# A change to a kernel

A Trainium2 kernel in raw Bass. Each change is traced through the code before it is run; then its result is given, and at the end why.

## The inputs

The reference program's inputs, by name, type and shape:

~~~text
x: float32 [4, 256, 256]
ctx_768: float32 [4, 4096, 192]
mask_BxS2_bf1: bool [4, 4096]
mask_BxS_bf1: bool [4, 256]
L0_xattn_Wq: float32 [256, 256]
L0_xattn_Wk: float32 [192, 256]
L0_xattn_Wv: float32 [192, 256]
L0_xattn_Wo: float32 [256, 256]
L0_attn_Wq: float32 [256, 512]
L0_attn_Wk: float32 [256, 512]
L0_attn_Wv: float32 [256, 512]
L0_attn_Wo: float32 [512, 256]
L0_ffn_gate_W: float32 [8, 256]
L0_ffn_gate_b: float32 [8]
L0_ffn_wi_W: float32 [1024, 256]
L0_ffn_wi_b: float32 [1024]
L0_ffn_wo_W: float32 [256, 1024]
L0_ffn_wo_b: float32 [256]
L0_ffn_lora_A: float32 [8, 4, 256]
L0_ffn_lora_B: float32 [8, 1024, 4]
L1_xattn_Wq: float32 [256, 128]
L1_xattn_Wk: float32 [192, 128]
L1_xattn_Wv: float32 [192, 256]
L1_xattn_W_film_in: float32 [256, 512]
L1_xattn_b_film_in: float32 [512]
L1_xattn_W_film_out: float32 [256, 512]
L1_xattn_b_film_out: float32 [512]
L1_xattn_g_norm_in: float32 [256]
L1_xattn_b_norm_in: float32 [256]
L1_xattn_g_norm_out: float32 [256]
L1_xattn_b_norm_out: float32 [256]
L1_xattn_g_ffn: float32 [256]
L1_xattn_b_ffn: float32 [256]
L1_xattn_W1: float32 [256, 1024]
L1_xattn_b1: float32 [1024]
L1_xattn_W2: float32 [1024, 256]
L1_xattn_b2: float32 [256]
L1_xattn_log_dt: float32 [256]
L1_xattn_A_re: float32 [256, 64]
L1_xattn_A_im: float32 [256, 64]
L1_xattn_C_re: float32 [256, 64]
L1_xattn_C_im: float32 [256, 64]
L1_xattn_D_skip: float32 [256]
L1_xattn_mod_gate: float32 []
L1_attn_Wq: float32 [256, 256]
L1_attn_bq: float32 [256]
L1_attn_Wk: float32 [256, 256]
L1_attn_bk: float32 [256]
L1_attn_Wv: float32 [256, 256]
L1_attn_bv: float32 [256]
L1_attn_Wp: float32 [256, 256]
L1_attn_bp: float32 [256]
L1_ffn_weight: float32 [256, 256]
L1_ffn_bias: float32 [256]
L1_ffn_delta_w: float32 [256, 8]
L1_ffn_delta_act: float32 [1]
~~~

## The kernel

This version passes the check below. Parts that the changes do not touch are left out, as marked.

~~~python
from contextlib import ExitStack, nullcontext
import numpy as np
import concourse.bass as bass
from concourse import mybir
F32 = mybir.dt.float32
BF16 = mybir.dt.bfloat16
I32 = mybir.dt.int32
U8 = mybir.dt.uint8
ALU = mybir.AluOpType
ACT = mybir.ActivationFunctionType
AX = mybir.AxisListType
NB, T, D, NK, CD = 4, 256, 256, 4096, 192
# ... lines 13 to 26 left out
    def up(self, key=None):
        self.n += self.step
        if key is not None:
            assert not self.counted or self.values[key] == self.n, key
            self.values[key] = self.n
        return self.sem, self.step
    def at(self, key):
        return self.sem, self.values[key] if self.counted else 1
# ... lines 35 to 45 left out
    def take(self, key, *until, hold=False):
        n = len(self.aps)
        i = next(k % n for k in range(self.i + 1, self.i + 1 + n) if not self.held[k % n])
        free, self.until[i], self.held[i] = self.until[i], until, hold
        self.i = i
        self.where[key] = i
        return self.aps[i], free
# ... lines 53 to 55 left out
    def at(self, key):
        return self.aps[self.where[key]]
# ... lines 58 to 68 left out
    at = [0] * n
# ... lines 70 to 78 left out
def mm(e, o, l, r, st, sp):
    return e.matmul(o, l, r, start=st, stop=sp, skip_group_check=True)
def acopy(e, o, i):
    return e.activation(o, i, ACT.Copy)
# ... lines 83 to 85 left out
def build(nc, dr, spec, out):
    ctx = ExitStack()
    with ctx:
# ... lines 89 to 94 left out
        def dsig(name):
            return sig("d_" + name, 16)
        names = [0]
        def sbt(c, name, shape, dt=F32):
            names[0] += 1
            return c.enter_context(nc.sbuf_tensor(f"{name}_{names[0]}", shape, dt))
# ... lines 101 to 113 left out
        X = sbt(ctx, "X", [128, 2 * NB, 256])
# ... lines 115 to 118 left out
        R = [ctx.enter_context(nc.psum_tensor(f"R{i}", [128, 1024], F32)) for i in range(3)]
        B2 = [ctx.enter_context(nc.psum_tensor(f"B{i}", [128, 512], F32)) for i in range(2)]
        t_const, cst = pack(ctx, "const")
        ident = cst["ident"]
        LC, LX = dsig("const"), dsig("x")
# ... lines 124 to 137 left out
        def norm_stats(e, i, src, S, key):
            for k in range(2):
                e.bn_stats(LNst[:, i, k, :], src[:, k, :]).then_inc(*S.up())
# ... lines 141 to 151 left out
        def transposes(e, ps, src):
            bv = ps[:, :].rearrange("p (a t) -> p a t", a=2)
            for dt in range(2):
                for k in range(2):
                    ins = tr(e, bv[:, dt, k * 128:k * 128 + 128], src[:, k, dt * 128:dt * 128 + 128])
# ... lines 157 to 159 left out
        def row2(v, n=256):
            return v.rearrange("p (o n) -> p o n", o=1).broadcast_to([128, 2, n])
        def load(e, name, t, S):
            e.dma_start(t[:, :], dr["pk_" + name]).then_inc(*S.up(name))
# ... lines 164 to 171 stand in the diff
            P = [sbt(c, f"P{i}", [128, 1024]) for i in range(3)]
            QS = [sbt(c, f"QS{i}", [100, 16, 256], BF16) for i in range(2)]
            QF = [sbt(c, f"QF{i}", [128, 2, 256], BF16) for i in range(3)]
            XN = sbt(c, "XN", [128, 2, 256])
            QR = XN
            NEG = sbt(c, "NEG", [128, 128], BF16)
# ... lines 178 to 193 left out
            SLOT_Q = [0, 1, 0, 2, 0, 1]
            ring, side = Slots(R[0:2]), Slots([R[2][:, 0:512], R[2][:, 512:1024], B2[0], B2[1]])
            KP, VPS, QP, BP, TP, OP = (sig("x0_" + n) for n in ("key_product", "value_product", "query_product", "bound_product",
                                                               "denominator", "out_product"))
            QK, PV = sig("x0_scores"), sig("x0_weighted")
            KC, EX, ASC = sig("x0_key_copy"), sig("x0_exp"), sig("x0_sum_copy")
            KD, VC, QC, BC, TC, XU = (sig("x0_" + n) for n in ("key_high", "value_copy", "query_parts", "bound", "normalised", "x_added"))
# ... lines 201 to 226 stand in the diff
                    jobs.append(("load_hla",))
                return jobs
            def beside(b, g, kt):
                more, jobs = b < NB - 1, []
                if g == 2 and more and kt in (4, 26):
                    jobs.append(("mask", b + 1, int(kt == 26)))
                if kt == 2 and b + g > 0:
                    jobs.append(("tail", *divmod(4 * b + g - 1, 4)))
                if kt == 6 and g == 0 and b > 0:
                    jobs.append(("out", b - 1))
                if kt in (5, 12, 18) and (g == 1 or g == 3 and more):
                    jobs.append(("bound", b + (g == 3), int(g == 1), (5, 12, 18).index(kt)))
                if g == 0 and 16 <= kt <= 30 and kt % 2 == 0:
                    jobs.append(("k", b, 1, (kt - 16) // 2))
                if g == 1 and more and kt in q_steps:
# ... lines 242 to 251 stand in the diff
            def tensor(e):
                def job(kind, b, *at):
# ... lines 254 to 280 stand in the diff
                            e.wait_ge(*s.at(k))
                        if b == 0:
                            e.wait_ge(*LC.at("const"))
                        e.wait_ge(*QC.at(("xn", b)))
                        transposes(e, ps, XN).then_inc(*QP.up(("tr", b)))
                    elif kind == "q" and at[0] == 2:
# ... lines 287 to 292 stand in the diff
                                ins = mm(e, ps[:, tl * 256:tl * 256 + 256], w["Wq"][:, kc, tl * 128:tl * 128 + 128], XT[:, kc, :], kc == 0, kc == 1)
                        ins.then_inc(*QP.up(("q", b)))
                    elif kind == "bound" and at[1] == 2:
                        tl = at[0]
                        ps, free = side.take(("bd", b, tl), (BC, ("top", b, tl)))
# ... lines 298 to 318 left out
                    elif kind == "max":
# ... lines 320 to 324 left out
                            reg["pe"] = e.alloc_register("max_flag_pe")
                        e.reg_load(reg["pe"], FLG[b % 2][g // 2][0:1, 0:1])
                        with e.If_ne(reg["pe"], 1):
# ... lines 328 to 336 stand in the diff
                            for u in range(32):
                                q8, c4 = u // 4, u % 4
                                qt, hh = q8 // 4, q8 % 4
                                if u >= 2:
                                    e.wait_ge(s_gd, done + u - 1)
                                for i in range(2):
                                    ks = slice(c4 * 1024 + i * 512, c4 * 1024 + i * 512 + 512)
# ... lines 344 to 357 left out
                def scores(p, kt):
                    b, g = divmod(p, 4)
                    buf = g % 2
                    ps, free = ring.take(("s", p, kt), (EX, (p, kt)))
                    for s, k in free:
                        e.wait_ge(*s.at(k))
                    if kt == 0:
# ... lines 365 to 373 stand in the diff
                        ins = mm(e, ps[:, hh * 256:hh * 256 + 256], KST[buf][0:100, hh, kt * 128:kt * 128 + 128],
                                 QS[b % 2][0:100, 4 * g + hh, :], True, True)
                    ins.then_inc(*QK.up((p, kt)))
                def weighted(p, kt):
                    b, g = divmod(p, 4)
                    if kt == 0:
                        for s, k in side.take(("acc", p), hold=True)[1]:
# ... lines 381 to 384 left out
                    if g == 0:
                        e.wait_ge(*VC.at((b, kt)))
# ... lines 387 to 391 left out
                    ins.then_inc(*PV.up((p, kt)))
                    if kt == 31:
                        side.release(("acc", p), (ASC, (b, g)))
                for p, kt in pairs:
# ... lines 396 to 401 left out
                    for j in beside(*divmod(p, 4), kt) + beside(*divmod(p, 4), kt + 1):
                        job(*j)
                weighted(4 * NB - 1, 30)
                weighted(4 * NB - 1, 31)
# ... lines 406 to 416 stand in the diff
                            e.wait_ge(*MRS.at(b - 1))
                        e.dma_start(MU[:, :], dr["m2"][b].rearrange("(a k) -> a k", k=128)).then_inc(*MUL.up(b))
                    elif kind == "k":
                        tl, ch = at
# ... lines 421 to 439 stand in the diff
                    e.wait_ge(*PV.at((p, 31)))
                    acopy(e, AS[:, :], side.at(("acc", p))[:, 0:256]).then_inc(*ASC.up(divmod(p, 4)))
                for p, kt in pairs:
                    for k0 in (kt, kt + 1):
                        e.wait_ge(*QK.at((p, k0)))
                        if k0 >= 3 or p > 0:
                            e.wait_ge(*PV.at((p, k0 - 3) if k0 >= 3 else (p - 1, k0 + 29)))
# ... lines 447 to 452 left out
            def vector(e):
                def job(kind, b, *at):
                    if kind == "mask" and at[0] == 1:
                        e.wait_ge(*MUL.at(b))
                        if b > 0:
                            e.wait_ge(*KDMA[0].at((b - 1, 0)))
                            e.wait_ge(*KDP[0].at((b - 1, 0)))
                            e.wait_ge(*KDMA[1].at((b - 1, 1)))
                            e.wait_ge(*KDP[1].at((b - 1, 1)))
                        e.tensor_scalar(MR[:, :], MU[:, :], -1.0, BIG0, ALU.add, ALU.mult).then_inc(*MRS.up(b))
                    elif kind == "k":
# ... lines 464 to 467 left out
                        if ch == 0 and b + tl > 0:
                            pb, g0 = (b, 0) if tl == 1 else (b - 1, 2)
                            e.wait_ge(*KDMA[0].at((pb, g0)))
                            e.wait_ge(*KDP[0].at((pb, g0)))
                            e.wait_ge(*KDMA[1].at((pb, g0 + 1)))
                            e.wait_ge(*KDP[1].at((pb, g0 + 1)))
                        e.wait_ge(*KC.at((b, tl, ch)))
                        e.tensor_copy(KS[0][:, cs], rt[:, :]).then_inc(*KD.up())
# ... lines 476 to 493 stand in the diff
                    elif kind == "q" and at[0] == 1:
                        e.wait_ge(*QP.at(("tr", b)))
                        e.tensor_copy(XT[:, :, :], two(side.at(("qt", b))[:, :])).then_inc(*QC.up(("xt", b)))
                    elif kind == "q" and at[0] == 2:
                        e.wait_ge(*QP.at(("q", b)))
                        e.tensor_scalar(QR[:, :, :], two(side.at(("q", b))[:, :]), 0.25, None, ALU.mult).then_inc(*QC.up(("sc", b)))
# ... lines 500 to 508 stand in the diff
                        e.wait_ge(*QC.now())
                        e.tensor_copy(QF[1][:, :, :], QR[:, :, :]).then_inc(*QC.up())
                        e.wait_ge(*QC.now())
                        e.tensor_tensor(QF[2][:, :, :], QR[:, :, :], QF[1][:, :, :], ALU.subtract).then_inc(*QC.up(("qf", b)))
                    elif kind == "bound":
                        tl, step = at
                        if step == 0:
                            e.wait_ge(*KD.now())
                            e.tensor_reduce(KMX[:, tl:tl + 1], KS[0][:, :], AX.X, ALU.max, apply_absolute_value=True).then_inc(*BC.up())
                        elif step == 1:
                            e.wait_ge(*BC.now())
                            e.wait_ge(*QC.at(("qmx", b)))
                            e.tensor_tensor(BW[:, 0:1], KMX[:, tl:tl + 1], QMX[:, tl:tl + 1], ALU.mult).then_inc(*BC.up())
                            e.wait_ge(*MRS.at(b))
                            e.tensor_reduce(BW[0:32, 1:2], MR[:, :], AX.X, ALU.max).then_inc(*BC.up())
                            e.wait_ge(*BC.now())
                            e.tensor_scalar(BW[0:32, 1:2], BW[0:32, 1:2], 0.0, None, ALU.is_ge).then_inc(*BC.up(("any", b, tl)))
                        else:
                            ps = side.at(("bd", b, tl))
                            e.wait_ge(*BP.at((b, tl)))
                            e.tensor_reduce(BW[0:1, 2:3], ps[0:1, 0:128], AX.X, ALU.max).then_inc(*BC.up())
                            e.tensor_reduce(BW[0:1, 3:4], ps[0:1, 128:256], AX.X, ALU.max).then_inc(*BC.up(("top", b, tl)))
# ... lines 531 to 535 left out
                    elif kind == "max":
# ... lines 537 to 539 left out
                        if b + g > 0:
                            e.wait_ge(*MROW.at(divmod(4 * b + g - 1, 4)))
# ... lines 542 to 548 left out
                        with e.If_ne(reg["dve"], 1):
                            for u in range(32):
                                e.wait_ge(s_gp, base + u + 1)
                                e.tensor_reduce(MX[:, u // 4, u % 4:u % 4 + 1], rs[u % 2][:, :], AX.X, ALU.max).then_inc(s_gd, 1)
                            e.drain()
                            e.tensor_reduce(M8[:, :], MX[:, :, :], AX.X, ALU.max).then_inc(s_gd, 1)
# ... lines 555 to 568 left out
                    elif kind == "tail":
                        g = at[0]
                        e.wait_ge(*TP.at((b, g)))
                        e.reciprocal(RC[:, :], side.at(("tail", b, g))[:, 0:256]).then_inc(*TC.up(("rc", b, g)))
# ... lines 573 to 576 left out
                    elif kind == "out":
                        xb = xrows(b)
                        e.wait_ge(*OP.at(b))
                        e.tensor_tensor(xb, two(side.at(("out", b))[:, :]), xb, ALU.add).then_inc(*XU.up(b))
                e.memset(NEG[:, :], -1.0).then_inc(*DI.up())
                e.memset(ONE[:, :], 1.0).then_inc(*DI.up("rows"))
                for j in begin():
                    job(*j)
                for p, kt in pairs:
                    for j in beside(*divmod(p, 4), kt) + beside(*divmod(p, 4), kt + 1):
# ... lines 587 to 600 stand in the diff
                        tl, ch = at
                        m = 8 * (2 * b + tl) + ch
                        cs = slice(ch * 512, ch * 512 + 512)
                        rt = RT[m % 3]
                        if ch == 0 and b + tl > 0:
                            pb, g0 = (b, 0) if tl == 1 else (b - 1, 2)
                            e.wait_ge(*KDMA[0].at((pb, g0)))
                            e.wait_ge(*KDP[0].at((pb, g0)))
                            e.wait_ge(*KDMA[1].at((pb, g0 + 1)))
# ... lines 610 to 613 left out
                        e.tensor_tensor(KS[2][:, cs], rt[:, :], KS[1][:, cs], ALU.subtract).then_inc(*KG.up(m))
                    elif kind == "q" and at[0] == 0:
                        if b == 0:
# ... lines 617 to 624 stand in the diff
                        g = at[0]
# ... lines 626 to 631 stand in the diff
                for j in begin():
                    job(*j)
                for p in range(4 * NB):
                    for j in ahead(*divmod(p, 4)):
                        if j[0] == "slots":
                            job(*j)
                    for kt in range(32):
                        for j in beside(*divmod(p, 4), kt):
# ... lines 640 to 645 stand in the diff
                for hh in hs:
                    r0 = 16 * ((4 * g + hh) % 8)
                    for s in range(6):
                        e.dma_start(KST[buf][16 * s:16 * s + 16, hh, :],
                                    KS[SLOT_K[s]][r0:r0 + 16, :]).then_inc(*S[buf].up((b, g) if hh == hs[-1] and s == 5 else None))
            def sync(e):
                def job(kind, *at):
# ... lines 653 to 660 stand in the diff
                                e.dma_start(KST[buf][96:97, hh, :].rearrange("o (a k) -> o a k", k=128), MR[:, :]).then_inc(*KDMA[buf].up())
                        k_slots(e, b, g, (0, 1), KDMA)
                    elif kind == "load_hla":
                        e.wait_ge(*KDMA[0].at((NB - 1, 2)))
                        e.wait_ge(*KDP[0].at((NB - 1, 2)))
# ... lines 666 to 685 stand in the diff
            return dict(tensor=tensor, vector=vector, scalar=scalar, gpsimd=gpsimd, sync=sync, slots=(ring, side))
        def stage_hla(c):
            w = pack(c, "hla", OV)[1]
# ... lines 689 to 696 left out
            M, V, S, NP = sig("hla_product"), sig("hla_masked"), sig("hla_copy"), sig("hla_root")
# ... lines 698 to 704 left out
            def tensor(e):
                def causal(nm, b, i, lhs, rhs):
# ... lines 707 to 712 left out
                    for j in range(4):
                        rows = slice(32 * j, 32 * j + 32)
                        mm(e, o[j][:, 0:256], lhs[rows, 0:128], rhs[rows, :], True, True)
                    for j in range(4):
                        rows = slice(32 * j, 32 * j + 32)
# ... lines 718 to 809 left out
            def scalar(e):
                for b, s in order:
                    XT, QT, WT, KN, VN, UT, UN, OT = (nb[nm, b % 2] for nm in ("XT", "QT", "WT", "KN", "VN", "UT", "UN", "OT"))
                    step, i = place(s)
                    if step == "f" or step == "a" and i > 0:
                        h = i if step == "f" else i - 1
                        e.wait_ge(*M.at(("o", b, h)))
                        acopy(e, OT[:, h, :], bank.at(("o", b, h))[:, 0:256]).then_inc(*S.up(("o", b, h)))
                    if step == "xt":
# ... lines 819 to 821 left out
                        acopy(e, XT[:, :, :], two(bank.at(("xt", b))[:, :])).then_inc(*S.up(("xt", b)))
                    elif step == "q":
                        e.wait_ge(*M.at(("q", b)))
                        acopy(e, QT[:, :, :], two(ring.at(("q", b))[:, :], 4)).then_inc(*S.up(("qt", b)))
                    elif step in ("kn", "vn"):
                        e.wait_ge(*M.at((step, b)))
                        acopy(e, (KN if step == "kn" else VN)[:, :, :], two(ring.at((step, b))[:, :])).then_inc(*S.up((step, b)))
                    elif step == "c":
                        e.wait_ge(*M.at(("w", b, i)))
                        acopy(e, WT[:, :], bank.at(("w", b, i))[:, 0:256]).then_inc(*S.up(("w", b, i)))
# ... lines 832 to 834 left out
                    elif step == "e":
                        e.wait_ge(*M.at(("ut", b, i)))
                        acopy(e, UN[:, :, :], two(bank.at(("ut", b, i))[:, 0:256])).then_inc(*S.up(("un", b, i)))
            def vector(e):
                def causal(nm, b, i, mask, dst):
                    for g in range(2):
                        src = two(ring.at((nm, b, i, g))[:, :])[:, :, 0:384]
                        e.wait_ge(*M.at((nm, b, i, g)))
                        e.tensor_tensor(dst[:, 2 * g:2 * g + 2, :], src, row2(mask, 384), ALU.mult).then_inc(*V.up((nm, b, i, g)))
# ... lines 844 to 873 left out
        def key_projection(c, w, bank):
            K1 = OV[:, 0:NK]
            CT = [sbt(c, f"CT{i}", [96, 2, 256]) for i in range(2)]
            def sync(e, b, ch):
                for n in (16 * b + 2 * ch, 16 * b + 2 * ch + 1):
# ... lines 879 to 881 left out
                    src = dr["ctxT"][b].rearrange("(k p) n -> p k n", p=96)[:, :, at:at + 256]
                    e.dma_start(CT[n % 2][:, :, :], src).then_inc(*CT1[n % 2].up(n))
            def tensor(e, b, ch):
# ... lines 885 to 887 left out
                for i in range(2):
# ... lines 889 to 891 left out
                    mm(e, o, w["Wk"][0:96, 1, :], CT[n % 2][:, 1, :], False, True).then_inc(*KM1.up(n))
            def scalar(e, b, ch):
                e.wait_ge(*KM1.at(16 * b + 2 * ch + 1))
                acopy(e, K1[:, ch * 512:ch * 512 + 512], bank.at(("k", b, ch))[:, :]).then_inc(*KC1.up((b, ch)))
            return dict(tensor=tensor, scalar=scalar, sync=sync)
        def stage_moe(c, x1a):
            t_moe, w = pack(c, "moe")
            XN = [sbt(c, f"XN{i}", [128, 2, 256]) for i in range(2)]
# ... lines 900 to 913 left out
            M, V, S, NP, GZ, LW = sig("moe_product"), sig("moe_vector"), sig("moe_inter"), sig("moe_root"), sig("moe_zero"), dsig("w_moe")
# ... lines 915 to 917 left out
            def jobs():
# ... lines 919 to 948 left out
            def tensor(e):
                for kind, *at in plan:
# ... lines 951 to 963 left out
                    elif kind == "moe":
# ... lines 965 to 972 left out
                        elif s == 2:
# ... lines 974 to 976 left out
                            if b == 0:
                                e.wait_ge(*LW.at("moe"))
# ... lines 979 to 1227 left out
        def stage_x1a(c, x1a):
# ... lines 1229 to 1240 left out
            XN = sbt(c, "XN", [128, 2, 256])
# ... lines 1242 to 1255 left out
            NP = 4 * NB
            M, S, V, G = sig("x1_product"), sig("x1_copy"), sig("x1_select"), sig("x1_sum")
            QV, MRV, GI = sig("x1_query"), sig("x1_mask_row"), sig("x1_pool_set")
            LM1, MUL, MRD = dsig("text_mask"), dsig("x1_mask"), dsig("x1_mask_rows")
# ... lines 1260 to 1277 left out
            def tensor(e):
# ... lines 1279 to 1299 left out
                def scores(p, ch):
# ... lines 1301 to 1313 left out
                    for n in range(2):
                        rows = slice(32 * (2 * hp + n), 32 * (2 * hp + n) + 32)
# ... lines 1316 to 1421 left out
            def vector(e):
# ... lines 1423 to 1431 left out
                def mask(b):
# ... lines 1433 to 1549 left out
            def sync(e):
# ... lines 1551 to 1560 left out
                def context_in(m, g):
                    if g >= 2 or m > 0:
                        e.wait_ge(*M.at(("c", m, g - 2) if g >= 2 else ("c", m - 1, g + 6)))
                    src = dr["ctxn"][m // 2].rearrange("(g p) d -> p g d", p=128)[:, g * 4:g * 4 + 4, :]
# ... lines 1565 to 1808 left out
        def stage_a1(c, views):
# ... lines 1810 to 1830 left out
            def tensor(e):
                def piece(b, p):
                    XN, XT = buf("XN", b), buf("XT", b)
# ... lines 1834 to 1857 left out
                def scores(u):
# ... lines 1859 to 1865 left out
                    for j in range(4):
                        rows = slice(32 * j, 32 * j + 32)
# ... lines 1868 to 1870 left out
                    for j in range(4):
                        rows = slice(32 * j, 32 * j + 32)
# ... lines 1873 to 1928 left out
            def scalar(e):
# ... lines 1930 to 1951 left out
                for u in range(NU + 1):
# ... lines 1953 to 1964 left out
                    if u > 0:
# ... lines 1966 to 1969 left out
                        acopy(e, buf("YT", b)[:, tl, :], bank.at(("pv", u - 1))[:, 0:256]).then_inc(*S.up(("yt", u - 1)))
            def vector(e):
                def piece(b, p):
# ... lines 1973 to 1979 left out
                    elif p in ("q", "k", "ks"):
# ... lines 1981 to 1990 left out
                        if p == "ks":
                            e.wait_ge(*V.at(("ks", b)))
# ... lines 1993 to 2047 left out
        def stage_q(c, views):
# ... lines 2049 to 2058 left out
            M, V, S, NP = sig("q_product"), sig("q_vector"), sig("q_copy"), sig("q_root")
# ... lines 2060 to 2078 left out
            def scalar(e):
                e.wait_ge(*LL["qf"].at("qf"))
                for src, dst in (("da", EDA), ("dw", EDW)):
                    e.activation(dst[:, :], w[src], ACT.Tanh, scale=4.0).then_inc(*S.up())
                    e.wait_ge(*S.now())
                    e.activation(dst[:, :], dst[:, :], ACT.Exp, scale=0.5 * LN2).then_inc(*S.up(src))
                for b, s in order:
                    if s == 4:
                        e.wait_ge(*M.at(("xt", b)))
                        dst = WT if b == "w" else nb["XT", b]
                        acopy(e, dst[:, :, :], two(bank.at(("xt", b))[:, :])).then_inc(*S.up(("xt", b)))
            def vector(e):
                def ts(o, x, s1, s2, o1, o2=None, key=None):
# ... lines 2092 to 2099 left out
                for b, s in order:
                    i = 0 if b == "w" else b
                    XN, AM, SCL, RCP, MK, CQ, PW = (nb[nm, i] for nm in ("XN", "AM", "SCL", "RCP", "MK", "CQ", "PW"))
                    src = w["W"] if b == "w" else XN[:, :, :]
# ... lines 2104 to 2108 left out
                    elif s == 1:
                        if b == "w":
                            e.wait_ge(*LL["qf"].at("qf"))
# ... lines 2112 to 2234 left out
def host_layout(I):
    f = np.float32
    z = lambda *s: np.zeros(s, f)
    def rows(wm, parts):
        k, n = wm.shape
        o = z(128, k // parts, n)
        o[:parts] = wm.reshape(k // parts, parts, n).transpose(1, 0, 2)
        return o
# ... lines 2243 to 2273 left out
    packs = {}
    packs["const"] = dict(ident=np.eye(128, dtype=f), nhalf=np.full((128, 2), -0.5, f))
    dup = lambda a: np.concatenate([a.T, a.T], axis=0)
    half = np.concatenate([np.ones((64, 1), f), np.zeros((64, 1), f)])
# ... lines 2278 to 2284 stand in the diff
                        DM=np.concatenate([DM, DM[:, :128]], axis=1))
    la = I["L0_ffn_lora_A"].reshape(32, 256)
    lb = z(128, 1024)
    lb[:32] = I["L0_ffn_lora_B"].transpose(0, 2, 1).reshape(32, 1024)
    gb = z(40)
    gb[:8] = I["L0_ffn_gate_b"]
    packs["moe"] = dict(GA=rows(np.concatenate([I["L0_ffn_gate_W"], la], axis=0).T, 128), gb=bcast(gb),
# ... lines 2292 to 2306 left out
        return np.concatenate([w0.reshape(k, 16, 16), w1.reshape(k, 16, 16)], axis=2).reshape(k, 512)
# ... lines 2308 to 2311 left out
    Wq, Wk, bq, bk = (a1[k] for k in ("Wq", "Wk", "bq", "bk"))
# ... lines 2313 to 2318 left out
    arrays, spec = {}, {}
# ... lines 2320 to 2327 left out
        spec[name] = (off, views)
    arrays["x"] = np.ascontiguousarray(I["x"]).reshape(1024, 256)
    arrays["ctxT"] = np.ascontiguousarray(I["ctx_768"].transpose(0, 2, 1))
    arrays["ctxn"] = np.ascontiguousarray(I["ctx_768"])
    arrays["m2"] = np.ascontiguousarray(I["mask_BxS2_bf1"]).view(np.uint8)
    arrays["m1"] = np.ascontiguousarray(np.ascontiguousarray(I["mask_BxS_bf1"]).view(np.uint8).reshape(8, 128).T)
    return arrays, spec
def kernel(**inputs):
    import concourse.bacc as _bacc
    from concourse.bass_utils import run_bass_kernel_spmd as _run
# ... lines 2338 to 2343 stand in the diff
    return r.results[0]["out_x"]
~~~

## The check

Each version is built for the chip and then run in the instruction-level simulator with its race detector on. The run must end, and the outputs must be finite and agree with the reference within bounds. A version can fail by a data race, a semaphore race, a deadlock, NaN or inf, wrong values, a read of memory that it has not written, or a refusal by the build. The simulator fills memory that was never written with NaN and refuses most reads of bytes that still belong to an earlier tile.

## Change 1, to the kernel above

~~~diff
--- before.py
+++ after.py
@@ -164,8 +164,9 @@
         def stage_x0(c):
             tw, w = pack(c, "x0")
             LW, LWQ = dsig("w_x0"), dsig("w_x0_keys")
-            CT = [sbt(c, f"CT{i}", [96, 2, 512]) for i in range(3)]
-            KST = [sbt(c, f"KST{i}", [100, 4, NK], BF16) for i in range(2)]
+            CT = [sbt(c, f"CT{i}", [128, 768]) for i in range(3)]
+            KST = [sbt(c, f"KST{i}", [128, 4, NK], BF16) for i in range(2)]
+            C0 = KST[1][:, :, :].rearrange("p h k -> p (h k)").bitcast(F32)
             KS = [OV[:, 2048 * i:2048 * i + 2048].bitcast(BF16) for i in range(3)]
             RT = [sbt(c, f"RT{i}", [128, 512]) for i in range(3)]
             VP = sbt(c, "VP", [128, 32, 287])
@@ -201,26 +202,40 @@
             MRS, MZ, DI = sig("x0_mask_row"), sig("x0_max_rows"), sig("x0_vector_set")
             KG, NP, GI = sig("x0_key_low"), sig("x0_root"), sig("x0_pool_set")
             CTL = [dsig(f"ct{i}") for i in range(3)]
-            MUL, QSL, MROW = dsig("mask"), [dsig("q_slots_first"), dsig("q_slots")], dsig("max_rows")
+            MUL, MROW = dsig("mask"), dsig("max_rows")
+            CT0, QSW, QSL = [dsig("ct_first"), dsig("ct_first_pool")], dsig("q_parts"), dsig("q_slots")
             KDMA, ONES = [dsig("k_slots0"), dsig("k_slots1")], dsig("ones")
             KDP = [dsig("k_slots_pool0"), dsig("k_slots_pool1")]
             s_gp, s_gd = sig("x0_max_tensor").sem, sig("x0_max_vector").sem
             reg = held
             def chunk(b, part, i):
                 return 24 * b + 8 * part + i
-            q_steps = [0, 8, 12, 14, 16, 18, 20, 22, 24, 26, 28]
+            def tokens(n):
+                return C0[:, n % 8 * 768:n % 8 * 768 + 768] if n < 16 else CT[n % 3]
+            def loaded(n):
+                return CT0[n % 8 // 4].at(n % 8) if n < 16 else CTL[n % 3].at(n)
+            def ctx_load(e, n):
+                b, i = n // 24, n % 8
+                if n < 24 * NB:
+                    S = CT0[n // 4] if n < 8 else CTL[n % 3]
+                    t, src = tokens(n), dr["ctxT"][b]
+                    e.dma_start(t[:, 0:512], src[0:128, i * 512:i * 512 + 512]).then_inc(*S.up())
+                    e.dma_start(t[0:64, 512:768], src[128:192, i * 512:i * 512 + 256]).then_inc(*S.up())
+                    e.dma_start(t[64:128, 512:768], src[128:192, i * 512 + 256:i * 512 + 512]).then_inc(*S.up(n))
+            q_steps = [0, 8, 16, 26]
             pairs = [(p, kt) for p in range(4 * NB) for kt in range(0, 32, 2)]
             def begin():
-                jobs = [("mask", 0, 0), ("q", 0, 0), ("k", 0, 0, 0), ("mask", 0, 1), ("q", 0, 1), ("k", 0, 0, 1)]
-                jobs.append(("q", 0, 2))
-                jobs += [("k", 0, 0, r) for r in range(2, 8)]
-                jobs.append(("slots", 0, 0))
-                jobs += [("q", 0, r) for r in range(3, 11)]
-                for kt in range(32):
-                    jobs.append(("v", 0, kt))
-                    if kt in (20, 24, 28):
-                        jobs.append(("bound", 0, 0, (kt - 20) // 4))
-                return jobs + [("max", 0, 0)]
+                jobs = [("mask", 0, 0), ("k", 0, 0, 0), ("q", 0, 0), ("k", 0, 0, 1), ("mask", 0, 1), ("q", 0, 1), ("k", 0, 0, 2), ("q", 0, 2)]
+                for r in range(3, 8):
+                    jobs += [("k", 0, 0, r), ("v", 0, *divmod(r - 3, 2))]
+                jobs += [("q", 0, 3), ("slots", 0, 0)]
+                for m in range(5, 16):
+                    jobs.append(("v", 0, *divmod(m, 2)))
+                    if m in (7, 9, 11):
+                        jobs.append(("bound", 0, 0, (m - 7) // 2))
+                    if m == 13:
+                        jobs.append(("max", 0, 0))
+                return jobs
             def ahead(b, g):
                 jobs = [("slots", b, g + 1)] if g < 3 else [("slots", b + 1, 0)] if b < NB - 1 else []
                 if g == 2 and b == NB - 1:
@@ -242,10 +257,10 @@
                     jobs.append(("q", b + 1, q_steps.index(kt)))
                 if g == 2 and more and 16 <= kt <= 30 and kt % 2 == 0:
                     jobs.append(("k", b + 1, 0, (kt - 16) // 2))
-                if g == 3 and more and kt >= 2:
-                    jobs.append(("v", b + 1, kt - 2))
-                if g == 0 and b > 0 and kt < 2:
-                    jobs.append(("v", b, kt + 30))
+                if g == 3 and more and kt >= 4 and kt % 2 == 0:
+                    jobs.append(("v", b + 1, *divmod(kt // 2 - 2, 2)))
+                if g == 0 and b > 0 and kt in (0, 2):
+                    jobs.append(("v", b, 7, kt // 2))
                 if kt == 24 and (g < 3 or more):
                     jobs.append(("max", *divmod(4 * b + g + 1, 4)))
                 return jobs
@@ -254,27 +269,43 @@
                     if kind == "k":
                         tl, ch = at
                         n = chunk(b, 2 * tl, ch)
-                        ps, free = side.take(("k", b, tl, ch), (KC, (b, tl, ch)))
-                        for s, k in free:
-                            e.wait_ge(*s.at(k))
+                        t, ts = tokens(n), slice(tl * 128, tl * 128 + 128)
+                        ps = []
+                        for i in range(2):
+                            o, free = side.take(("k", b, tl, ch, i), (KC, (b, tl, ch)))
+                            ps.append(o[:, 0:256])
+                            for s, k in free:
+                                e.wait_ge(*s.at(k))
                         if n == 0:
-                            e.wait_ge(*LWQ.at("qk"))
-                        e.wait_ge(*CTL[n % 3].at(n))
-                        mm(e, ps[:, :], w["Wk"][0:96, 0, tl * 128:tl * 128 + 128], CT[n % 3][:, 0, :], True, False)
-                        mm(e, ps[:, :], w["Wk"][0:96, 1, tl * 128:tl * 128 + 128], CT[n % 3][:, 1, :], False, True).then_inc(*KP.up((b, tl, ch)))
+                            e.wait_ge(*LWQ.at("k"))
+                        e.wait_ge(*loaded(n))
+                        for i in range(2):
+                            mm(e, ps[i], w["WkA"][:, ts], t[:, i * 256:i * 256 + 256], True, False)
+                        for i in range(2):
+                            rows = slice(64 * i, 64 * i + 64)
+                            ins = mm(e, ps[i], w["WkB"][rows, ts], t[rows, 512:768], False, True)
+                        ins.then_inc(*KP.up((b, tl, ch)))
                     elif kind == "v":
-                        kt = at[0]
-                        n = chunk(b, 1, kt // 4)
-                        ks = slice(kt % 4 * 128, kt % 4 * 128 + 128)
-                        ps, free = side.take(("v", b, kt), (VC, (b, kt)))
-                        for s, k in free:
-                            e.wait_ge(*s.at(k))
-                        if b == 0 and kt == 0:
+                        ch, r = at
+                        n = chunk(b, 1, ch)
+                        t, kts = tokens(n), (4 * ch + r, 4 * ch + r + 2)
+                        ps = []
+                        for kt in kts:
+                            o, free = side.take(("v", b, kt), (VC, (b, kt)))
+                            ps.append(o[:, 0:256])
+                            for s, k in free:
+                                e.wait_ge(*s.at(k))
+                        if b == 0 and ch + r == 0:
                             e.wait_ge(*LW.at("x0"))
-                        if kt % 4 == 0:
-                            e.wait_ge(*CTL[n % 3].at(n))
-                        mm(e, ps[:, 0:256], CT[n % 3][:, 0, ks], w["Wv"][0:96, 0, :], True, False)
-                        mm(e, ps[:, 0:256], CT[n % 3][:, 1, ks], w["Wv"][0:96, 1, :], False, True).then_inc(*VPS.up((b, kt)))
+                        if r == 0:
+                            e.wait_ge(*loaded(n))
+                        for i in range(2):
+                            ks = slice((r + 2 * i) * 128, (r + 2 * i) * 128 + 128)
+                            mm(e, ps[i], t[:, ks], w["WvA"][:, :], True, False)
+                        for i in range(2):
+                            rows = slice(64 * i, 64 * i + 64)
+                            ins = mm(e, ps[i], t[rows, 512 + r * 128:512 + r * 128 + 128], w["WvB"][rows, :], False, True)
+                        ins.then_inc(*VPS.up((b, ch, r)))
                     elif kind == "q" and at[0] == 1:
                         ps, free = side.take(("qt", b), (QC, ("xt", b)))
                         for s, k in free:
@@ -287,6 +318,8 @@
                         ps, free = side.take(("q", b), (QC, ("sc", b)))
                         for s, k in free:
                             e.wait_ge(*s.at(k))
+                        if b == 0:
+                            e.wait_ge(*LWQ.at("q"))
                         e.wait_ge(*QC.at(("xt", b)))
                         for tl in range(2):
                             for kc in range(2):
@@ -328,9 +361,7 @@
                             for j, (_, free) in enumerate(taken):
                                 for s, k in free:
                                     e.wait_ge(*s.at(k))
-                            e.wait_ge(*QSL[1].at((b, 7)))
-                            if b == 0:
-                                e.wait_ge(*QSL[0].at((0, 3)))
+                            e.wait_ge(*QSL.at(b))
                             e.wait_ge(*ONES.at(1))
                             e.wait_ge(*KDMA[buf].at((b, g)))
                             e.wait_ge(*KDP[buf].at((b, g)))
@@ -365,9 +396,7 @@
                         e.wait_ge(*MROW.at((b, g)))
                         e.wait_ge(*KDMA[buf].at((b, g)))
                         e.wait_ge(*KDP[buf].at((b, g)))
-                        e.wait_ge(*QSL[1].at((b, 7)))
-                        if b == 0:
-                            e.wait_ge(*QSL[0].at((0, 3)))
+                        e.wait_ge(*QSL.at(b))
                         if p == 0:
                             e.wait_ge(*ONES.at(1))
                     for hh in range(4):
@@ -406,11 +435,6 @@
                 job("tail", NB - 1, 3)
                 job("out", NB - 1)
             def scalar(e):
-                def ctx_load(n):
-                    if n < 24 * NB:
-                        b, i = n // 24, n % 8
-                        src = dr["ctxT"][b].rearrange("(k p) n -> p k n", p=96)[:, :, i * 512:i * 512 + 512]
-                        e.dma_start(CT[n % 3][:, :, :], src).then_inc(*CTL[n % 3].up(n))
                 def job(kind, b, *at):
                     if kind == "mask" and at[0] == 0:
                         if b > 0:
@@ -421,19 +445,22 @@
                         n = chunk(b, 2 * tl, ch)
                         m = 8 * (2 * b + tl) + ch
                         e.wait_ge(*KP.at((b, tl, ch)))
-                        ctx_load(n + 3)
+                        if n >= 16:
+                            ctx_load(e, n + 3)
                         if m >= 3:
                             e.wait_ge(*KG.at(m - 3))
-                        acopy(e, RT[m % 3][:, :], side.at(("k", b, tl, ch))[:, :]).then_inc(*KC.up((b, tl, ch)))
-                    elif kind == "q" and b == 0 and 3 <= at[0] < 7:
-                        q_slots(e, 0, at[0] - 3, QSL[0])
-                    elif kind == "v" and at[0] % 4 == 3:
-                        e.wait_ge(*VPS.at((b, at[0])))
-                        ctx_load(chunk(b, 1, at[0] // 4) + 3)
-                for n in range(3):
-                    ctx_load(n)
+                        for i in range(2):
+                            ins = acopy(e, RT[m % 3][:, i * 256:i * 256 + 256], side.at(("k", b, tl, ch, i))[:, 0:256])
+                        ins.then_inc(*KC.up((b, tl, ch)))
+                    elif kind == "v" and at[1] == 1 and b > 0:
+                        e.wait_ge(*VPS.at((b, *at)))
+                        ctx_load(e, chunk(b, 1, at[0]) + 3)
+                for n in range(4):
+                    ctx_load(e, n)
                 for j in begin():
                     job(*j)
+                for n in range(16, 19):
+                    ctx_load(e, n)
                 def sums(p):
                     if p > 0:
                         e.wait_ge(*TC.at(("ot", *divmod(p - 1, 4))))
@@ -476,18 +503,19 @@
                         e.wait_ge(*KD.now())
                         e.tensor_tensor(rt[:, :], rt[:, :], KS[0][:, cs], ALU.subtract).then_inc(*KD.up(m))
                     elif kind == "v":
-                        kt = at[0]
-                        if kt == 0:
+                        ch, r = at
+                        if b + ch + r == 0:
                             e.wait_ge(*GI.at("ones"))
                         if b > 0:
-                            e.wait_ge(*PV.at((4 * b - 1, kt)))
-                        e.wait_ge(*VPS.at((b, kt)))
-                        e.tensor_copy(VP[:, kt, 0:272].rearrange("p (h d) -> p h d", d=17)[:, :, 0:16],
-                                      side.at(("v", b, kt))[:, 0:256].rearrange("p (h d) -> p h d", d=16)).then_inc(*VC.up((b, kt)))
+                            e.wait_ge(*PV.at((4 * b - 1, 4 * ch + r + 2)))
+                        e.wait_ge(*VPS.at((b, ch, r)))
+                        for kt in (4 * ch + r, 4 * ch + r + 2):
+                            e.tensor_copy(VP[:, kt, 0:272].rearrange("p (h d) -> p h d", d=17)[:, :, 0:16],
+                                          side.at(("v", b, kt))[:, 0:256].rearrange("p (h d) -> p h d", d=16)).then_inc(*VC.up((b, kt)))
                     elif kind == "q" and at[0] == 0:
                         xb = xrows(b)
-                        if b == 0:
-                            e.wait_ge(*LX.at("x"))
+                        if b < 2:
+                            e.wait_ge(*LX.at(("x0", "x")[b]))
                         norm_stats(e, 0, xb, QC, ("ve", b))
                         e.wait_ge(*NP.at(b))
                         norm_apply(e, 0, xb, XN, QC, ("xn", b))
@@ -500,9 +528,7 @@
                         e.wait_ge(*QC.now())
                         e.tensor_reduce(QMX[:, :], QR[:, :, :], AX.X, ALU.max, apply_absolute_value=True).then_inc(*QC.up(("qmx", b)))
                         if b > 0:
-                            e.wait_ge(*QSL[1].at((b - 1, 7)))
-                            if b == 1:
-                                e.wait_ge(*QSL[0].at((0, 3)))
+                            e.wait_ge(*QSW.at(b - 1))
                         e.tensor_copy(QF[0][:, :, :], QR[:, :, :]).then_inc(*QC.up())
                         e.wait_ge(*QC.now())
                         e.tensor_tensor(QR[:, :, :], QR[:, :, :], QF[0][:, :, :], ALU.subtract).then_inc(*QC.up())
@@ -587,14 +613,6 @@
                         job(*j)
                 job("tail", NB - 1, 3)
                 job("out", NB - 1)
-            def q_slots(e, b, h8, S):
-                if h8 % 4 == 0:
-                    e.wait_ge(*QC.at(("qf", b)))
-                    if b >= 2:
-                        e.wait_ge(*QK.at((4 * b - 5, 31)))
-                for s in range(6):
-                    e.dma_start(QS[b % 2][16 * s:16 * s + 16, h8:16:8, :],
-                                QF[SLOT_Q[s]][16 * h8:16 * h8 + 16, :, :]).then_inc(*S.up((b, h8) if s == 5 else None))
             def gpsimd(e):
                 def job(kind, b, *at):
                     if kind == "k":
@@ -617,8 +635,18 @@
                             e.wait_ge(*LC.at("const"))
                         e.wait_ge(*QC.at(("ve", b)))
                         norm_root(e, 0).then_inc(*NP.up(b))
-                    elif kind == "q" and at[0] >= (3 if b > 0 else 7):
-                        q_slots(e, b, at[0] - 3, QSL[1])
+                    elif kind == "q" and at[0] == 3:
+                        e.wait_ge(*QC.at(("qf", b)))
+                        if b >= 2:
+                            e.wait_ge(*QSL.at(b - 2))
+                        for k in range(3):
+                            e.dma_start(dr["x0_q"][b % 2, k].rearrange("(a p) t -> p a t", p=128), QF[k][:, :, :]).then_inc(*QSW.up(b if k == 2 else None))
+                        if b >= 2:
+                            e.wait_ge(*QK.at((4 * b - 5, 31)))
+                        e.wait_ge(*QSW.at(b))
+                        for s in range(6):
+                            e.dma_start(QS[b % 2][16 * s:16 * s + 16, :, :],
+                                        dr["x0_q"][b % 2, SLOT_Q[s]].rearrange("(h j) t -> j h t", j=16)).then_inc(*QSL.up(b if s == 5 else None))
                     elif kind == "slots":
                         k_slots(e, b, at[0], (2, 3), KDP)
                     elif kind == "max":
@@ -626,6 +654,8 @@
                         e.wait_ge(*MZ.at((b, g)))
                         for j in range(3):
                             e.dma_start(QS[b % 2][97 + j:98 + j, 4 * g:4 * g + 4, :], MB[j][:, :]).then_inc(*MROW.up((b, g) if j == 2 else None))
+                for n in range(4, 8):
+                    ctx_load(e, n)
                 e.memset(VP[:, :, :], 0.0).then_inc(*GI.up())
                 e.wait_ge(*GI.now())
                 e.memset(VP[:, :, 0:272].rearrange("p k (h d) -> p k h d", d=17)[:, :, :, 16], 1.0).then_inc(*GI.up("ones"))
@@ -640,6 +670,8 @@
                             job(*j)
             def k_slots(e, b, g, hs, S):
                 buf = g % 2
+                if 4 * b + g == 1:
+                    e.wait_ge(*VPS.at((0, 7, 1)))
                 if 4 * b + g >= 2:
                     e.wait_ge(*QK.at((4 * b + g - 2, 31)))
                 e.wait_ge(*KG.at(8 * (2 * b + g // 2) + 7))
@@ -653,8 +685,14 @@
                     if kind == "slots":
                         b, g = at
                         buf, p = g % 2, 4 * b + g
+                        if p == 1:
+                            e.wait_ge(*VPS.at((0, 7, 1)))
                         if p >= 2:
                             e.wait_ge(*QK.at((p - 2, 31)))
+                        if p < 2:
+                            for r in range(97, 100):
+                                e.dma_start(KST[p][r:r + 1, :, :].rearrange("o h k -> o (h k)").rearrange("o (a k) -> o a k", k=128),
+                                            NEG[:, :]).then_inc(*KDMA[p].up())
                         if g < 2:
                             e.wait_ge(*MRS.at(b))
                             for hh in range(4):
@@ -666,20 +704,20 @@
                         e.wait_ge(*KDMA[1].at((NB - 1, 3)))
                         e.wait_ge(*KDP[1].at((NB - 1, 3)))
                         load(e, "hla", OV[:, 0:spec["hla"][0]], LH)
-                nq = spec["x0"][1]["Wv"][0]
-                e.dma_start(tw[:, 0:nq], dr["pk_x0"][:, 0:nq]).then_inc(*LWQ.up("qk"))
+                nq, nv = (spec["x0"][1][k][0] for k in ("Wq", "WvA"))
+                e.dma_start(tw[:, 0:nq], dr["pk_x0"][:, 0:nq]).then_inc(*LWQ.up("k"))
+                xr = dr["x"].rearrange("(a p) d -> p a d", p=128)
+                e.dma_start(X[:, 0:2, :], xr[:, 0:2, :]).then_inc(*LX.up("x0"))
                 load(e, "const", t_const, LC)
-                e.dma_start(X[:, :, :], dr["x"].rearrange("(a p) d -> p a d", p=128)).then_inc(*LX.up("x"))
-                e.dma_start(tw[:, nq:], dr["pk_x0"][:, nq:]).then_inc(*LW.up("x0"))
+                e.dma_start(tw[:, nq:nv], dr["pk_x0"][:, nq:nv]).then_inc(*LWQ.up("q"))
+                e.dma_start(tw[:, nv:], dr["pk_x0"][:, nv:]).then_inc(*LW.up("x0"))
                 e.wait_ge(*DI.at("rows"))
                 for i in range(2):
-                    for r in range(97, 100):
-                        e.dma_start(KST[i][r:r + 1, :, :].rearrange("o h k -> o (h k)").rearrange("o (a k) -> o a k", k=128),
-                                    NEG[:, :]).then_inc(*KDMA[i].up())
                     e.dma_start(QS[i][96:97, :, :].rearrange("o h k -> o (h k)").rearrange("o (a k) -> o a k", k=128),
                                 ONE[:, :]).then_inc(*ONES.up(i))
                 for j in begin():
                     job(*j)
+                e.dma_start(X[:, 2:8, :], xr[:, 2:8, :]).then_inc(*LX.up("x"))
                 for p in range(4 * NB):
                     for j in ahead(*divmod(p, 4)):
                         job(*j)
@@ -2278,7 +2316,9 @@
     packs["s4d"] = dict(ldt=bcast(I["L1_xattn_log_dt"]), Are=dup(I["L1_xattn_A_re"]), Aim=dup(I["L1_xattn_A_im"]),
                         Cre=dup(I["L1_xattn_C_re"]), Cim=dup(I["L1_xattn_C_im"]), q4=half * f(0.25), qpi=half * f(0.5 * np.pi),
                         lv=bcast(np.arange(16, dtype=f)), lu=bcast(16 * np.arange(16, dtype=f)), hpi=np.full((128, 1), 0.5 * np.pi, f))
-    packs["x0"] = dict(Wq=rows(I["L0_xattn_Wq"], 128), Wk=rows(I["L0_xattn_Wk"], 96), Wv=rows(I["L0_xattn_Wv"], 96),
+    twice = lambda a: np.concatenate([a, a], axis=0)
+    Wk0, Wv0 = I["L0_xattn_Wk"], I["L0_xattn_Wv"]
+    packs["x0"] = dict(WkA=Wk0[0:128], WkB=twice(Wk0[128:192]), Wq=rows(I["L0_xattn_Wq"], 128), WvA=Wv0[0:128], WvB=twice(Wv0[128:192]),
                        Wo=rows(padrows(I["L0_xattn_Wo"]), 128), E17=E17, B16=B16)
     packs["hla"] = dict(Wq=rows(I["L0_attn_Wq"], 128), Wk=rows(I["L0_attn_Wk"], 128), Wv=rows(I["L0_attn_Wv"], 128),
                         Wo=rows(I["L0_attn_Wo"], 128), DA=np.concatenate([DA, DA[:, :128]], axis=1),
@@ -2338,6 +2378,7 @@
     arrays, spec = host_layout({k: np.asarray(v) for k, v in inputs.items()})
     nc = _bacc.Bacc("TRN2", target_bir_lowering=False, num_devices=1)
     dr = {k: nc.dram_tensor("in_" + k, a.shape, mybir.dt.from_np(a.dtype), kind="ExternalInput").ap() for k, a in arrays.items()}
+    dr["x0_q"] = nc.dram_tensor("x0_q", (2, 3, 256, 256), mybir.dt.bfloat16, kind="Internal").ap()
     out = nc.dram_tensor("out_x", (NB, T, D), F32, kind="ExternalOutput").ap()
     build(nc, dr, spec, out)
     r = _run(nc, [{"in_" + k: a for k, a in arrays.items()}], core_ids=[0])
~~~

### Trace

1. Hunks in diff order.
- CT becomes three [128,768] buffers. KST grows to 128 partitions, and C0 is an F32 view of KST[1].
- QSL becomes one semaphore. CT0 (two) and QSW are new. `tokens`, `loaded` and `ctx_load` are added, and `q_steps`, `begin` and `beside` are rescheduled.
- Tensor `k` and `v` take two side slots each, with a K=128 pass and a K=64 pass. LWQ splits into "k" and "q".
- Scalar does two copies per `k`. Its loads start at n=0..3, then 16..18 after `begin`.
- Vector `v` copies two kt per job, LX splits, and QF waits on QSW.
- Gpsimd sends QF through DRAM `x0_q` and loads n=4..7.
- `k_slots` and sync `slots` wait on VPS for p=1. The NEG row loads move into `slots`.
- The host packs WkA/WkB/WvA/WvB, and an internal DRAM tensor is added.

2. Space and C0 bounds. CT falls from 4096 to 3072 bytes per buffer. More partitions in KST add no bytes per partition. C0 has 4·4096·2/4 = 8192 F32 columns, and n%8=7 ends at 6144. It fits.

3. Does chunk layout match the matmuls? Columns 0:512 hold channels 0..127. Columns 512:768 hold channels 128..191, with tokens 0..255 on partitions 0..63 and tokens 256..511 on 64..127. For `k`, i=1 reads `t[64:128, 512:768]`, tokens 256..511, into ps[1]. For `v` with r=1, i=1, the first pass reads columns 384:512, and the second reads partitions 64:128, columns 640:768, which are tokens 384..511. WkB and WvB are duplicated by `twice`, so both row halves hold the weights. Values agree.

4. Row tiles and banks. The two K=64 matmuls use row groups 0 and 64 and may overlap. The Trainium skill's PSUM page forbids different row tiles in one bank. The side slots are R[2][:,0:512], R[2][:,512:1024], B2[0] and B2[1], which are separate 2 KiB banks, and two consecutive takes differ even with one held. Each chain's start=True pass clears only its own bank.

5. Is KST[1] overwritten while still read as C0? The last C0 reader is `v` (0,7,1). Sync and `k_slots` both have `e.wait_ge(*VPS.at((0, 7, 1)))` for p=1, and tensor matmuls finish in order. NEG rows for KST[1] come after that wait. Closed on both queues.

6. CT reuse. n=16,17,18 go to CT[1], CT[2], CT[0]. Job n=16 waits KP and then loads 19 into CT[1]; n=23 loads 26. For b=1, `v` r=1 waits VPS and loads n+3. Each CTL semaphore has one chunk in flight, its three DMAs waited for as a whole.

7. VP rewrite. At g=3, kt=4, job (0,0) writes kt 0 and 2 after PV 2. At kt=30, m=13 gives (6,1), writing 25 and 27 after PV 27. Jobs (7,0) and (7,1) fall at kt 0 and 2 of the next batch, using PV 30 and 31. VC is raised per kt, so the g=0 readers are served.

8. Query route. DRAM row a·128+p gives head a·8+p//16, the same head as the removed `h8:16:8` form. The read waits QSW.at(b). Reuse of the DRAM half waits QSL.at(b-2), reuse of QS waits QK(4b-5,31), and reuse of QF waits QSW.at(b-1). Tensor waits QSL.at(b) before its scores. No gap appears here.

9. LX. Sync issues "x" only after `begin`, whose slot job needs KG of chunk 7. Vector reached that chunk after waiting for "x0". So the first wait is already satisfied before the second DMA exists.

10. Does CT0 have the same separation? Scalar runs `for n in range(4): ctx_load(e, n)` with no wait between. For n<8 the choice is `S = CT0[n // 4]`, so n=0..3 all use CT0[0]. Each chunk issues three DMAs of 16, so keys 0,1,2,3 have values 48, 96, 144, 192, and twelve DMAs are in flight on one counter. Tensor `k` (0,0,0) executes `e.wait_ge(*loaded(n))`, which is CT0[0] ≥ 48. Nothing makes chunk 1's loads follow that wait.

11. Can other increments meet 48? The skill's DMA page says that one queue gives no completion order, and that with two DMAs in flight on one semaphore an intermediate wait can pass on the later DMA's engine completions. Chunk 0's slow engines can therefore be absent while chunks 1..3 bring the count to 48. Tensor would then read C0[:,0:768] before it has landed. The same holds for 96 and 144. Gpsimd repeats it for n=4..7 on CT0[1].

12. LWQ has the same form. Sync issues "k" (16) and later "q" (32) with only other DMA starts between them, while tensor waits LWQ ≥ 16 for WkA/WkB. The removed code had only "qk" on that semaphore, and three CTL semaphores with one chunk in flight each.

13. Two scalar copies with one increment: the second copy carries KC, and the ScalarE queue is strict FIFO, so this is less worrying. The body of `sig` is left out; the printed `up` and `at` only add and look up values.

14. Ranking. No deadlock, shape or value fault was found. The faults met first are the intermediate waits on LWQ and CT0, where increments of different unordered DMAs can meet one threshold. They exist on every schedule as an ordering defect. The associated stale read is only possible, so a semaphore race is the expected report. The remaining doubt is whether the checker credits order to one queue.

Verdict before the run: it fails with a semaphore race (chance of passing: 27 in 100).

### Result

The version failed with a semaphore race.

~~~text
SemaphoreRace: PE (I-53) waits for semaphore $118 d_w_x0_keys >= 16, which can be met by SP (I-24581) (incremented it to 16) and also by SP (I-24584) (incremented it to 32): on hardware the wait may pass after either.
~~~

## Trying a fix

Step 12 found it: $118 d_w_x0_keys is LWQ, PE's >= 16 is the "k" wait, and SP's increments to 16 and 32 are "k" and "q". Each needs its own semaphore. Steps 10 and 11 show the same slip on CT0, so every first chunk gets one.

~~~diff
--- before.py
+++ after.py
@@ -164,5 +164,5 @@
         def stage_x0(c):
             tw, w = pack(c, "x0")
-            LW, LWQ = dsig("w_x0"), dsig("w_x0_keys")
+            LW, LWK, LWQ = dsig("w_x0"), dsig("w_x0_keys"), dsig("w_x0_queries")
             CT = [sbt(c, f"CT{i}", [128, 768]) for i in range(3)]
             KST = [sbt(c, f"KST{i}", [128, 4, NK], BF16) for i in range(2)]
@@ -204,5 +204,5 @@
             CTL = [dsig(f"ct{i}") for i in range(3)]
             MUL, MROW = dsig("mask"), dsig("max_rows")
-            CT0, QSW, QSL = [dsig("ct_first"), dsig("ct_first_pool")], dsig("q_parts"), dsig("q_slots")
+            CT0, QSW, QSL = [dsig(f"ct_first{i}") for i in range(8)], dsig("q_parts"), dsig("q_slots")
             KDMA, ONES = [dsig("k_slots0"), dsig("k_slots1")], dsig("ones")
             KDP = [dsig("k_slots_pool0"), dsig("k_slots_pool1")]
@@ -214,9 +214,9 @@
                 return C0[:, n % 8 * 768:n % 8 * 768 + 768] if n < 16 else CT[n % 3]
             def loaded(n):
-                return CT0[n % 8 // 4].at(n % 8) if n < 16 else CTL[n % 3].at(n)
+                return CT0[n % 8].at(n % 8) if n < 16 else CTL[n % 3].at(n)
             def ctx_load(e, n):
                 b, i = n // 24, n % 8
                 if n < 24 * NB:
-                    S = CT0[n // 4] if n < 8 else CTL[n % 3]
+                    S = CT0[n] if n < 8 else CTL[n % 3]
                     t, src = tokens(n), dr["ctxT"][b]
                     e.dma_start(t[:, 0:512], src[0:128, i * 512:i * 512 + 512]).then_inc(*S.up())
@@ -278,5 +278,5 @@
                                 e.wait_ge(*s.at(k))
                         if n == 0:
-                            e.wait_ge(*LWQ.at("k"))
+                            e.wait_ge(*LWK.at("k"))
                         e.wait_ge(*loaded(n))
                         for i in range(2):
@@ -706,5 +706,5 @@
                         load(e, "hla", OV[:, 0:spec["hla"][0]], LH)
                 nq, nv = (spec["x0"][1][k][0] for k in ("Wq", "WvA"))
-                e.dma_start(tw[:, 0:nq], dr["pk_x0"][:, 0:nq]).then_inc(*LWQ.up("k"))
+                e.dma_start(tw[:, 0:nq], dr["pk_x0"][:, 0:nq]).then_inc(*LWK.up("k"))
                 xr = dr["x"].rearrange("(a p) d -> p a d", p=128)
                 e.dma_start(X[:, 0:2, :], xr[:, 0:2, :]).then_inc(*LX.up("x0"))
~~~

The key weights then wait for 16 on a semaphore with one DMA, and each first chunk for 48 on a semaphore with exactly its three DMAs, so no foreign increment can meet either count. The patch adds seven semaphores; the total in use rests on left-out lines. The first race may have hidden a fault in the query route, the paired copies or the reuse of KST[1], though none shows in the printed code. Chance of passing: 72 in 100.

The patched version passed the check.

The run confirms that the patched version meets the check; it was not run on a chip. The patch cures the fault: each affected wait now needs the full total of its own load, and no overlap of loads is given up. The `CT0` edits were not tested alone. `LX` still carries two loads on one semaphore and passed. The build also settles the semaphore total that the forecast left open.

## Why change 1 failed

The deciding rule is that, where several DMAs raise one semaphore, a DMA's increment left out of a wait's count is safe only when ordered after the wait or after the counted increments. Here the later load is ordered after neither. The Trainium skill's DMA page adds that completion is not FIFO per issuer and a later DMA's engines can fill an earlier threshold, so a chip can be harmed too. Before the change, only "qk" used this semaphore.

The trace in hindsight. The verdict before the run was right: steps 10 to 12 hold, and step 12 names the wait in the message. The result settles step 14's doubt: the checker gives no credit for completion order to these two loads issued from SP. The `CT0` fault was not in the message, which names one semaphore; by the code it is real. Step 9's reading of `LX` agrees with the pass, since the patched version leaves those two loads on one semaphore. Step 13 rests partly on the left-out body of `sig`.

To carry over. When several DMAs raise one semaphore, look at each count below the total that some wait uses. An increment left out of that count is safe when it is ordered after the wait, or after all the increments that the wait counts. If it is ordered after neither, the count does not prove that the intended load has landed; give the loads separate semaphores, or wait for the total of all the loads that can be in flight.
